# A change to a kernel

A Trainium2 kernel in raw Bass. Each change is traced through the code before it is run; then its result is given, and at the end why.

## The inputs

The reference program's inputs, by name, type and shape:

~~~text
L0_attn_query: float32 [2, 512, 256]
L0_attn_w_q: float32 [256, 2048]
L0_attn_b_q: float32 [2048]
L0_attn_w_k: float32 [256, 2048]
L0_attn_b_k: float32 [2048]
L0_attn_w_v: float32 [256, 2048]
L0_attn_b_v: float32 [2048]
L0_attn_w_o: float32 [2048, 256]
L0_attn_b_o: float32 [256]
L0_ffn_wg_router: float32 [32, 256]
L0_ffn_w_gate: float32 [32, 256, 176]
L0_ffn_w_up: float32 [32, 256, 176]
L0_ffn_w_down: float32 [32, 176, 256]
L0_ffn_ws_gate: float32 [256, 352]
L0_ffn_ws_up: float32 [256, 352]
L0_ffn_ws_down: float32 [352, 256]
L0_c: float32 [2, 256]
L0_wmod: float32 [256, 1536]
L1_attn_Wq: float32 [192, 256]
L1_attn_Wk: float32 [192, 256]
L1_attn_Wv: float32 [384, 256]
L1_attn_Wa: float32 [6, 256]
L1_attn_Wb: float32 [6, 256]
L1_attn_A_log: float32 [6]
L1_attn_dt_bias: float32 [6]
L1_attn_conv_q_w: float32 [192, 1, 4]
L1_attn_conv_k_w: float32 [192, 1, 4]
L1_attn_conv_v_w: float32 [384, 1, 4]
L1_attn_Wg: float32 [384, 256]
L1_attn_norm_w: float32 [64]
L1_attn_Wo: float32 [256, 384]
L1_ffn_gate_w: float32 [32, 256]
L1_ffn_w_gate_up: float32 [32, 256, 352]
L1_ffn_w_down: float32 [32, 176, 256]
L1_ffn_ws_gate_up: float32 [256, 704]
L1_ffn_ws_down: float32 [352, 256]
L1_c: float32 [2, 256]
L1_wmod: float32 [256, 1536]
~~~

## The kernel

This version passes the check below. Parts that the changes do not touch are left out, as marked.

~~~python
from contextlib import ExitStack, contextmanager
import numpy as np
import concourse.bass as bass
import concourse.mybir as mybir
F32 = mybir.dt.float32
# ... lines 6 to 11 stand in the diff
P = 128
B, T, D = 2, 512, 256
TOK = B * T
NT = TOK // P
TB = T // P
KT = D // P
NMOD = 6 * D
HEADS, HD = 16, 128
SCALE = float(HD) ** -0.5
E, TOPK, F = 32, 6, 176
FH = F // 2
FS = 2 * F
HOTS = 4
EARLY = 3
FS_CHUNKS = [(0, 128), (128, 128), (256, 96)]
CAP = [2 * (TOK * TOPK // E), 48]
GROUPS, GTOP = 8, 3
ROUTE_SCALE = 16.0
SLOTS = 384
SB = SLOTS // P
DH, DK, DV = 6, 32, 64
QKV = DH * (2 * DK + DV)
CH = 96
NCH = QKV // CH
TAPS = 4
LEVELS = [2, 4, 8, 16, 32, 64]
NEG = -1.0e30
CF = {}
_at = 0
for _n, _w in (("ident", P), ("after", P), ("upto", P), ("ones", DK), ("base0", E), ("base1", E),
               ("token", NT), ("lev", (len(LEVELS) + 1) * P)):
    CF[_n] = (_at, _at + _w)
    _at += _w
CF_W = _at
CB = {}
_at = 0
for _n, _w in (("ident", P), ("future", P), ("past", P), ("before", P), ("ones", P), ("iota", P)):
    CB[_n] = (_at, _at + _w)
    _at += _w
CB_W = _at
def constants():
    i = np.arange(P)
    cf = np.zeros((P, CF_W), np.float32)
    cf[:, slice(*CF["ident"])] = np.eye(P)
    cf[:, slice(*CF["after"])] = i[:, None] > i[None, :]
    cf[:, slice(*CF["upto"])] = i[:, None] <= i[None, :]
    cf[:, slice(*CF["ones"])] = 1.0
    for n in (0, 1):
        cf[:, slice(*CF[f"base{n}"])] = (np.arange(E) * CAP[n] - E * CAP[n])[None, :]
    cf[:, slice(*CF["token"])] = i[:, None] + P * np.arange(NT)[None, :]
    at = CF["lev"][0]
    for s in [1] + LEVELS:
        j, k = i[:, None], i[None, :]
        cf[:, at:at + P] = (j // (2 * s) == k // (2 * s)) & (j // s % 2 == 0) & (k // s % 2 == 1)
        at += P
    cb = np.zeros((P, CB_W), np.float32)
    cb[:, slice(*CB["ident"])] = np.eye(P)
    cb[:, slice(*CB["future"])] = np.where(i[None, :] > i[:, None], NEG, 0.0)
    cb[:, slice(*CB["past"])] = np.where(i[None, :] < i[:, None], NEG, 0.0)
    cb[:, slice(*CB["before"])] = i[:, None] < i[None, :]
    cb[:, slice(*CB["ones"])] = 1.0
    cb[:, slice(*CB["iota"])] = i[None, :]
    return cf, cb.astype(mybir.dt.np(BF16))
SEMS = []
@contextmanager
def stage(nc, *names, gathers=0):
    NAMES["stage"] = NAMES.get("stage", 0) + 1
    guards = [nc.semaphore(f"{n}_s{NAMES['stage']}") for n in names]
    sems = [g.__enter__() for g in guards]
    SEMS.append((gathers, guards, sems))
    yield sems
def renew(nc):
    with nc.Block() as block:
        @block.sync
        def _(sp):
            for n, _, sems in SEMS:
                for s in sems[n:]:
# ... lines 89 to 104 left out
class Modulation:
    NAMES = ["c_in", "silu_done", "rep_done", "rows_full", "rows_used"]
    FILLS = [(b, c) for b in range(B) for c in range(NMOD // 512)]
    def __init__(self, nc, k, ctx, sems, layer):
        self.nc, self.k, self.layer = nc, k, layer
        self.c_in, self.silu_done, self.rep_done, self.rows_full, self.rows_used = sems
# ... lines 111 to 117 left out
    def scalar_silu(self, act):
        act.wait_ge(self.c_in, 32)
        self.nc.scalar.activation(self.ct[:], self.ct[:], ACT.Silu).then_inc(self.silu_done, 1)
# ... lines 121 to 132 left out
    def scalar_rows(self, act):
        for n, (b, c) in enumerate(self.FILLS):
            act.wait_ge(self.rows_full, n + 1)
            self.nc.scalar.copy(self.k.mod[:, self.layer, b, 512 * c:512 * c + 512],
# ... lines 137 to 148 left out
class Norm:
    NAMES = ["moments", "root", "shaped", "scaled", "hT_full", "hT_used"]
    def __init__(self, nc, k, ctx, sems, layer, shift, banks):
        self.nc, self.k, self.layer, self.shift, self.banks = nc, k, layer, shift, banks
        self.moments, self.root, self.shaped, self.scaled, self.hT_full, self.hT_used = sems
# ... lines 154 to 156 left out
    def vector_moments(self, step, half):
# ... lines 158 to 164 left out
        s = slice(half * TB, (half + 1) * TB)
        v.tensor_scalar_add(self.rt[:, s], self.mv[:, s, 1], 1e-5).then_inc(self.moments, 1)
    def scalar_root(self, act, half):
        s = slice(half * TB, (half + 1) * TB)
        act.wait_ge(self.moments, half + 1)
        self.nc.scalar.activation(self.rt[:, s], self.rt[:, s], ACT.Sqrt).then_inc(self.root, 1)
    def vector_scale(self, dve, step, half):
        v, k = self.nc.vector, self.k
        s = slice(half * TB, (half + 1) * TB)
# ... lines 174 to 176 left out
        for t in tiles:
            last = v.tensor_scalar(k.h[:, t], k.x[:, t], self.mv[:, t, 0:1], self.rt[:, t:t + 1],
                                   ALU.subtract, ALU.mult)
# ... lines 180 to 194 left out
        for kt in range(KT):
# ... lines 196 to 202 left out
    def scalar_evacuate(self, act, half):
        for kt in range(KT):
            act.wait_ge(self.hT_full, half * KT + kt + 1)
            self.nc.scalar.copy(self.k.hT[:, kt, half * T:(half + 1) * T],
# ... lines 207 to 248 left out
def attention_stage(nc, k, attn):
    names = ["w0_in", "w1_in", "bias_in", "pj0_full", "pj1_full", "pj0_used", "pj1_used", "s_full", "max_done",
             "p_done", "sums_inv", "p_scaled", "t0_full", "t1_full", "t0_used", "t1_used", "o_full", "o_used"]
    with stage(nc, *names) as sems, ExitStack() as ctx:
        (w0_in, w1_in, bias_in, pj0_full, pj1_full, pj0_used, pj1_used, s_full, max_done, p_done, sums_inv,
         p_scaled, t0_full, t1_full, t0_used, t1_used, o_full, o_used) = sems
        w_in = [w0_in, w1_in]
        pj_full, pj_used = [pj0_full, pj1_full], [pj0_used, pj1_used]
        def sb(name, shape, dt=F32):
            return ctx.enter_context(sbuf(nc, name, shape, dt))
# ... lines 259 to 272 left out
        with nc.Block() as block:
            @block.sync
            def _(sp):
                sp.dma_start(bias[:], k.ins["b_qkv"]).then_inc(bias_in, 16)
                for h in range(2):
                    sp.dma_start(w[:, h], k.ins["w_qkv"][h]).then_inc(w_in[h], 16)
                def load(h, slot):
                    sp.wait_ge(pj_full[1], 3 * (h - 1))
                    sp.dma_start(w[:, slot], k.ins["w_qkv"][bass.ds(h, 1)].rearrange("o p a b c -> (o p) a b c")
                                 ).then_inc(w_in[slot], 16)
# ... lines 283 to 286 left out
            def _(pe):
                pe.wait_ge(bias_in, 16)
                fill = [0, 0]
                def project(h, slot, parts, banks=(0, 1)):
                    if "q" in parts:
                        pe.wait_ge(w_in[slot], 8 * (h - slot) + 16)
# ... lines 293 to 311 left out
                def scores(h, slot, b):
                    u = 2 * h + b
                    pe.wait_ge(pj_used[b], 3 * h + 2)
                    for n, tiles in enumerate(s_banks):
                        if not (isinstance(u, int) and u == 0):
                            pe.wait_ge(p_done, 3 * u + n - 2)
                        for q, col in tiles:
                            nk = (q + 1) * P
                            nc.tensor.matmul(k.ps[:, S0 + n, col:col + nk],
                                             qT[:, slot, b * T + q * P:b * T + (q + 1) * P],
                                             kT[:, slot, b * T:b * T + nk], start=True, stop=False)
                            last = nc.tensor.matmul(k.ps[:, S0 + n, col + nk - P:col + nk], k.identb, k.future,
# ... lines 324 to 381 left out
            def _(dve):
# ... lines 383 to 388 left out
                def maxima(h, b):
                    u = 2 * h + b
                    for n, tiles in enumerate(s_banks):
                        dve.wait_ge(s_full, 3 * u + n + 1)
                        for q, col in tiles:
                            last = nc.vector.tensor_reduce(nmax[:, b, q:q + 1], k.ps[:, S0 + n, col:col + (q + 1) * P],
# ... lines 395 to 416 left out
                dve.sem_inc(t0_used, 1)
# ... lines 418 to 437 left out
            def _(act):
# ... lines 439 to 444 left out
                def evac_v(h, slot, b):
                    act.wait_ge(pj_full[b], 3 * h + 3)
                    nc.scalar.copy(v[:, slot, b * TB:(b + 1) * TB].rearrange("p t d -> p (t d)"),
                                   k.ps[:, PJ + b, :]).then_inc(pj_used[b], 1)
                def exponentials(h, b):
# ... lines 450 to 452 left out
                    for n, tiles in enumerate(s_banks):
                        act.wait_ge(max_done, 3 * u + n + 1)
                        for q, col in tiles:
                            last = nc.scalar.activation(pr[:, b, at[q][0]:at[q][1]],
                                                        k.ps[:, S0 + n, col:col + (q + 1) * P], ACT.Exp,
                                                        bias=nmax[:, b, q:q + 1], accum_out=sums[:, b, q:q + 1])
                        last.then_inc(p_done, 1)
                def evac_t1(h, b):
                    act.wait_ge(t1_full, 2 * h + b + 1)
                    nc.scalar.copy(pt[:, b, 512:1024], k.ps[:, T0 + 1, :]).then_inc(t1_used, 1)
# ... lines 463 to 480 left out
                act.sem_inc(t1_used, 1)
                act.sem_inc(o_used, 1)
# ... lines 483 to 491 left out
class AttentionOut:
    NAMES = ["b_in", "y_full", "y_used"]
    def __init__(self, nc, k, ctx, sems, attn, wo):
        self.nc, self.k, self.attn, self.wo = nc, k, attn, wo
        self.b_in, self.y_full, self.y_used = sems
# ... lines 497 to 500 left out
    def tensor_tile(self, pe, t, bank):
# ... lines 502 to 509 left out
        last.then_inc(self.y_full, 1)
    def vector_tile(self, dve, step, t, bank):
# ... lines 512 to 514 left out
        dve.wait_ge(self.y_full, t + 1)
        step(v.tensor_tensor(y, k.ps[:, bank, 0:D], self.bo[:], ALU.add))
        dve.sem_inc(self.y_used, 1)
# ... lines 518 to 527 left out
class DeltaOut:
    NAMES = ["w_in", "n_in", "sq_done", "sum_done", "root_done", "w_done", "og_done", "t_full", "t_used", "y_full",
             "y_used"]
    NJ = DH * DV // P
    def __init__(self, nc, k, ctx, sems, gate, o_all):
        self.nc, self.k, self.gate, self.o_all = nc, k, gate, o_all
        (self.w_in, self.n_in, self.sq_done, self.sum_done, self.root_done, self.w_done, self.og_done, self.t_full,
         self.t_used, self.y_full, self.y_used) = sems
        def sb(name, shape):
            return ctx.enter_context(sbuf(nc, name, shape, F32))
# ... lines 538 to 543 left out
    def sync_loads(self, sp):
        sp.dma_start(self.wo[:], self.k.ins["w_o1"]).then_inc(self.w_in, 16)
        for i in range(P // DV):
            sp.dma_start(self.nw[i * DV:(i + 1) * DV, :], self.k.ins["norm_w"].unsqueeze(1)).then_inc(self.n_in, 16)
    def gpsimd_before(self, pool):
        g_ = self.nc.gpsimd
        for t in range(NT):
            g_.tensor_tensor(self.o_all[:, t], self.o_all[:, t], self.gate[:, t], ALU.mult).then_inc(self.sq_done, 1)
            pool.wait_ge(self.sq_done, 2 * t + 1)
            g_.tensor_tensor(self.sq[:, t], self.o_all[:, t], self.o_all[:, t], ALU.mult).then_inc(self.sq_done, 1)
    def vector_before(self, dve, step, half):
        v, ms = self.nc.vector, self.ms[:, half * TB:(half + 1) * TB]
        if half == 0:
            dve.wait_ge(self.w_in, 16)
# ... lines 558 to 573 left out
    def scalar_tile(self, act, t):
        act.wait_ge(self.t_full, t + 1)
        if t >= 2:
            act.wait_ge(self.y_full, t - 1)
        self.nc.scalar.copy(self.ogT[:, t % 2].rearrange("p j t -> p (j t)"),
# ... lines 579 to 587 left out
    def tensor_tile(self, pe, t, bank):
# ... lines 589 to 599 left out
        last.then_inc(self.y_full, 1)
    def vector_tile(self, dve, step, t, bank):
        v, k, y = self.nc.vector, self.k, self.y[:, t % 2]
        dve.wait_ge(self.y_full, t + 1)
        step(v.tensor_tensor(y, k.ps[:, bank, 0:D], k.mod[:, 1, t // TB, 2 * D:3 * D], ALU.mult))
        dve.sem_inc(self.y_used, 1)
        step(v.tensor_tensor(k.x[:, t], k.x[:, t], y, ALU.add))
def route_stage(nc, k, n, h_dram, Residual, *residual_buffers):
    cap, trash, na = CAP[n], E * CAP[n], E * CAP[n] // P
    HIT, OUT = 10.0, -1.0e4
    TAKEN, NONE = 3.0e38, -3.0e38
    names = ["w_in", "logits_full", "key_done", "exp_done", "sel_done", "place_full", "hot_b_done", "hot_a_done",
             "rhs_done", "hot_used", "dve_step", "ws_in", "gu_full", "gate_done", "act_done",
             "y_full", "y_done", "h_out"]
    with stage(nc, *names) as sems, stage(nc, *Norm.NAMES) as norm_sems, \
            stage(nc, *Residual.NAMES) as residual_sems, ExitStack() as ctx:
        (w_in, logits_full, key_done, exp_done, sel_done, place_full, hot_b_done, hot_a_done, rhs_done,
         hot_used, dve_step, ws_in, gu_full, gate_done, act_done, y_full, y_done, h_out) = sems
        def sb(name, shape, dt=F32):
            return ctx.enter_context(sbuf(nc, name, shape, dt))
# ... lines 620 to 641 left out
        wgu = sb("wsgu", [P, KT, 2, FS])
        wd = sb("wsd", [P, 3, D])
        gate = sb("sgate", [P, 2, T])
        up = sb("sup", [P, 2, T])
        ac = sb("sact", [P, 3, TOK])
        iota = k.cb[:, slice(*CB["iota"])]
        before, ones = k.cb[:, slice(*CB["before"])], k.cb[:, slice(*CB["ones"])]
        LOGITS, TABLE, GUB, YB = 0, 1, 2, 6
# ... lines 650 to 652 left out
        with nc.Block() as block:
            @block.sync
            def _(sp):
                residual.sync_loads(sp)
                sp.dma_start(wr[:], k.ins[f"router{n}"]).then_inc(w_in, 16)
                sp.dma_start(wgu[:], k.ins[f"ws_gu{n}"]).then_inc(ws_in, 16)
                for c, (at, w) in enumerate(FS_CHUNKS):
                    sp.dma_start(wd[0:w, c], k.ins[f"ws_down{n}"][at:at + w, :]).then_inc(ws_in, 16)
# ... lines 661 to 664 left out
            def _(pe):
                def shared_gate_up(m):
                    half, c, at, w = units[m]
                    if m >= 2:
                        pe.wait_ge(gate_done, m - 1)
                    for gu in range(2):
                        for kt in range(KT):
                            last = nc.tensor.matmul(k.ps[0:w, GUB + 2 * (m % 2) + gu, :], wgu[:, kt, gu, at:at + w],
                                                    k.hT[:, kt, half * T:(half + 1) * T],
                                                    start=kt == 0, stop=kt == KT - 1)
                    last.then_inc(gu_full, 1)
                def shared_down(t):
                    pe.wait_ge(act_done, 3 * (t // TB + 1))
                    if t < 2:
                        pe.wait_ge(residual.y_used, NT)
                    else:
                        pe.wait_ge(y_done, t - 1)
                    for c, (at, w) in enumerate(FS_CHUNKS):
                        last = nc.tensor.matmul(k.ps[:, YB + t % 2, 0:D], ac[0:w, c, t * P:(t + 1) * P], wd[0:w, c],
                                                start=c == 0, stop=c == 2)
                    last.then_inc(y_full, 1)
                for t in range(NT):
                    residual.tensor_tile(pe, t, YB + t % 2)
# ... lines 688 to 695 left out
                pe.wait_ge(w_in, 16)
# ... lines 697 to 721 left out
            def _(act):
                def shared_act(m):
                    half, c, at, w = units[m]
                    act.wait_ge(gu_full, m + 1)
                    if m >= 2:
                        act.wait_ge(act_done, m - 1)
                    nc.scalar.copy(up[0:w, m % 2], k.ps[0:w, GUB + 2 * (m % 2) + 1, :])
                    nc.scalar.activation(gate[0:w, m % 2], k.ps[0:w, GUB + 2 * (m % 2), :], ACT.Silu
                                         ).then_inc(gate_done, 1)
# ... lines 731 to 745 left out
                for t in range(NT):
                    act.wait_ge(y_full, t + 1)
                    nc.scalar.copy(k.sh[:, t], k.ps[:, YB + t % 2, 0:D]).then_inc(y_done, 1)
# ... lines 749 to 755 left out
            def _(pool):
# ... lines 757 to 759 left out
                for m, (half, c, at, w) in enumerate(units):
                    pool.wait_ge(gate_done, m + 1)
                    nc.gpsimd.tensor_tensor(ac[0:w, c, half * T:(half + 1) * T], gate[0:w, m % 2], up[0:w, m % 2],
                                            ALU.mult).then_inc(act_done, 1)
            @block.vector
            def _(dve):
# ... lines 766 to 771 left out
                for half in range(2):
                    for t in range(half * TB, (half + 1) * TB):
                        residual.vector_tile(dve, step, t, YB + t % 2)
# ... lines 775 to 777 left out
                step(v.tensor_copy(lg[:], k.ps[:, LOGITS, 0:NT * E].rearrange("p (t e) -> p t e", e=E)))
                if n == 1:
                    step(v.tensor_reduce(gx[:, :, 0:GROUPS], lg[:].rearrange("p t (g e) -> p t g e", g=GROUPS),
                                         axis=X, op=ALU.max))
                    for t in range(NT):
                        last = v.max(gm[:, t], gx[:, t, 0:GROUPS])
                    step(last)
                    step(v.memset(gm[:, :, GTOP:8], NONE))
                    for t in range(NT):
                        last = v.match_replace(gx[:, t], gm[:, t], gx[:, t], TAKEN)
                    step(last)
                    step(v.tensor_scalar(gx[:], gx[:], 1.0e38, None, ALU.is_ge))
                    step(v.tensor_tensor(lg[:].rearrange("p t (g e) -> p t g e", g=GROUPS),
                                         lg[:].rearrange("p t (g e) -> p t g e", g=GROUPS),
                                         gx[:, :, 0:GROUPS].unsqueeze(3).broadcast_to([P, NT, GROUPS, E // GROUPS]),
                                         ALU.mult))
                step(v.tensor_reduce(mx[:], lg[:], axis=X, op=ALU.max))
                step(v.tensor_tensor(lg[:], lg[:], mx[:].unsqueeze(2).broadcast_to([P, NT, E]), ALU.subtract))
                v.tensor_scalar_max(key[:, :, 0:E], lg[:], -88.0).then_inc(key_done, 1)
                dve.wait_ge(key_done, 1)
                for t in range(NT):
                    last = v.max(m8[:, t], key[:, t, 0:E])
                step(last)
                step(v.memset(m8[:, :, TOPK:8], OUT))
                for t in range(NT):
                    last = v.match_replace(rep[:, t], m8[:, t], key[:, t], HIT)
                step(last)
                step(v.tensor_scalar(sel[:], rep[:, :, 0:E], HIT / 2, None, ALU.is_ge))
                v.tensor_copy(selb[:], sel[:]).then_inc(sel_done, 1)
                dve.wait_ge(exp_done, 1)
                step(v.tensor_reduce(z[:], ex[:], axis=X, op=ALU.add))
                step(v.reciprocal(z[:], z[:]))
                step(v.tensor_tensor(ex[:], ex[:], z[:].unsqueeze(2).broadcast_to([P, NT, E]), ALU.mult))
                step(v.tensor_tensor(ex[:], ex[:], sel[:], ALU.mult))
                if n == 0:
                    step(v.tensor_reduce(z[:], ex[:], axis=X, op=ALU.add))
                    step(v.tensor_scalar_add(z[:], z[:], 1e-20))
                    step(v.reciprocal(z[:], z[:]))
                    step(v.tensor_tensor(ex[:], ex[:], z[:].unsqueeze(2).broadcast_to([P, NT, E]), ALU.mult))
                else:
                    step(v.tensor_scalar(ex[:], ex[:], ROUTE_SCALE, None, ALU.mult))
                dve.wait_ge(place_full, 1)
                place = k.ps[:, LOGITS, 0:NT * E].rearrange("p (t e) -> p t e", e=E)
                base = k.cf[:, slice(*CF[f"base{n}"])].unsqueeze(1).broadcast_to([P, NT, E])
                step(v.tensor_scalar(valid[:], place, float(cap), None, ALU.is_lt))
                step(v.tensor_tensor(ex[:], ex[:], valid[:], ALU.mult))
                step(v.tensor_tensor(sv[:], place, base, ALU.add))
                step(v.tensor_tensor(sv[:], sv[:], valid[:], ALU.mult))
                step(v.scalar_tensor_tensor(sv[:], sv[:], float(trash + 1), sel[:], ALU.add, ALU.mult))
                step(v.tensor_scalar_add(sv[:], sv[:], -1.0))
                for t in range(NT):
                    last = v.max(s8[:, t], sv[:, t])
                step(last)
                top = s8[:, :, 0:TOPK]
                step(v.tensor_scalar(ai[:], top, -63.5, 1.0 / P, ALU.add, ALU.mult))
                step(v.tensor_copy(af[:], ai[:]))
                step(v.scalar_tensor_tensor(bf[:], af[:], -float(P), top, ALU.mult, ALU.add))
                for t in range(NT):
                    if t >= HOTS:
                        dve.wait_ge(hot_used, t - HOTS + 1)
                        dve.wait_ge(rhs_done, t - HOTS + 1)
                    v.tensor_tensor(hot_a[:, t % HOTS], iota[:, 0:na].unsqueeze(1).broadcast_to([P, TOPK, na]),
                                    af[:, t].unsqueeze(2).broadcast_to([P, TOPK, na]), ALU.is_equal
                                    ).then_inc(hot_a_done, 1)
                    v.tensor_tensor(hot_b[:, t % HOTS], iota.unsqueeze(1).broadcast_to([P, TOPK, P]),
                                    bf[:, t].unsqueeze(2).broadcast_to([P, TOPK, P]), ALU.is_equal
                                    ).then_inc(hot_b_done, 1)
                step(v.tensor_copy(k.slot[:], top))
                step(v.tensor_tensor(eq[:], sv[:].unsqueeze(2).broadcast_to([P, NT, TOPK, E]),
                                     top.unsqueeze(3).broadcast_to([P, NT, TOPK, E]), ALU.is_equal))
                step(v.tensor_tensor(eq[:], eq[:], ex[:].unsqueeze(2).broadcast_to([P, NT, TOPK, E]), ALU.mult))
# ... lines 849 to 857 stand in the diff
    WS = 4
# ... lines 859 to 884 stand in the diff
                def load(e, slot):
                    sp.dma_start(wgu[:, slot], k.ins[f"w_gu{n}"][bass.ds(e, 1)]
                                 .rearrange("o p a b c -> (o p) a b c")).then_inc(w_in[slot], 16)
                    sp.dma_start(wd[:, slot], k.ins[f"w_down{n}"][bass.ds(e, 1)]
                                 .rearrange("o p a b -> (o p) a b")).then_inc(w_in[slot], 16)
                for e in range(WS):
# ... lines 891 to 897 stand in the diff
                nc.gpsimd.memset(zero[:], 0.0).then_inc(zero_done, 1)
                def gather(g, slot):
                    nc.gpsimd.tensor_copy(ids[:, slot], k.table[:, bass.ds(g * SB, SB)]).then_inc(ids_done, 1)
                    pool.wait_ge(ids_done, g + 1)
                    pool.sem_inc(ids_seen, 1)
                    for s in range(SB):
                        nc.gpsimd.indirect_dma_start(
                            out=xe[:, slot, s], out_offset=None, in_=h_dram,
                            in_offset=bass.IndirectOffsetOnAxis(ap=ids[:, slot, s:s + 1], axis=0),
                        ).then_inc(x_in[slot], 16)
                for g in range(XS):
# ... lines 909 to 949 stand in the diff
                        transpose(turn, i + 2)
                    if per > 1 and i == U - 1:
                        if not last:
                            transpose(turn, GU)
                        down(turn, i)
                    if not (last and i == U - 1):
                        gate_up(turn, i + 1)
                    if not (per > 1 and i == U - 1):
                        down(turn, i)
                for j in range(XS):
                    transpose(0, j)
                gate_up(0, 0)
                with pe.Fori(0, turns - 1) as turn:
                    for i in range(U):
                        step(turn, i, False)
                for i in range(U):
                    step(turns - 1, i, True)
            @block.scalar
            def _(act):
                def output(turn, i):
                    e, slot = turn * U + i, i % 2
# ... lines 971 to 993 stand in the diff
                    if per > 1 and i == U - 1 and not last:
                        slots_on_chip(turn, GU)
# ... lines 996 to 1002 stand in the diff
                    for i in range(U):
                        step(turn, i, False)
                for i in range(U):
                    step(turns - 1, i, True)
                for s in y_out:
                    act.wait_ge(s, 16 + 16 * E // 2)
# ... lines 1009 to 1023 stand in the diff
                    if per > 1 and i == U - 1 and not last:
# ... lines 1025 to 1031 stand in the diff
                    for i in range(U):
                        step(turn, i, False)
                for i in range(U):
                    step(turns - 1, i, True)
class Combine:
    NAMES = ["g0_in", "g1_in", "g2_in", "g3_in", "tile_done"]
    BUFS = 4
    def __init__(self, nc, k, ctx, sems, n, y_dram):
        self.nc, self.k, self.n, self.y_dram = nc, k, n, y_dram
        self.g_in, self.tile_done = sems[:self.BUFS], sems[self.BUFS]
        self.rows = ctx.enter_context(sbuf(nc, "rows", [P, self.BUFS, TOPK, D], F32))
        self.acc = ctx.enter_context(sbuf(nc, "acc", [P, 2, D], F32))
    def gpsimd_tile(self, pool, t):
        if t >= self.BUFS:
            pool.wait_ge(self.tile_done, t - self.BUFS + 1)
        for c in range(TOPK):
            self.nc.gpsimd.indirect_dma_start(
                out=self.rows[:, t % self.BUFS, c], out_offset=None, in_=self.y_dram,
                in_offset=bass.IndirectOffsetOnAxis(ap=self.k.slot[:, t, c:c + 1], axis=0),
            ).then_inc(self.g_in[t % self.BUFS], 16)
    def vector_tile(self, dve, step, t):
        v, k, acc = self.nc.vector, self.k, self.acc[:, t % 2]
        dve.wait_ge(self.g_in[t % self.BUFS], 16 * TOPK * (t // self.BUFS + 1))
        for c in range(TOPK):
            step(v.scalar_tensor_tensor(acc, self.rows[:, t % self.BUFS, c], k.wk[:, t, c:c + 1],
                                        k.sh[:, t] if c == 0 else acc, ALU.mult, ALU.add))
        step(v.tensor_tensor(acc, acc, k.mod[:, self.n, t // TB, 5 * D:6 * D], ALU.mult))
        step(v.tensor_tensor(k.x[:, t], k.x[:, t], acc, ALU.add))
        dve.sem_inc(self.tile_done, 1)
def last_stage(nc, k, y_dram, out):
    with stage(nc, *Combine.NAMES, gathers=Combine.BUFS) as sems, stage(nc, "dve_step", "out_done") as (
            dve_step, out_done), ExitStack() as ctx:
        combine = Combine(nc, k, ctx, sems, 1, y_dram)
        with nc.Block() as block:
            @block.gpsimd
            def _(pool):
                for t in range(NT):
                    combine.gpsimd_tile(pool, t)
            @block.vector
            def _(dve):
                step = Steps(dve, dve_step)
                for t in range(NT):
                    combine.vector_tile(dve, step, t)
            @block.sync
            def _(sp):
                for t in range(NT):
                    sp.wait_ge(combine.tile_done, t + 1)
                    sp.dma_start(out[:, t], k.x[:, t]).then_inc(out_done, 16)
                sp.wait_ge(out_done, 16 * NT)
SK, SKB, SQ, SQG, SKBG, SKE, SVB = range(7)
def delta_project_stage(nc, k, y_dram, qkv, gate, g, scl, tot):
    names = ["w_in", "v_in", "ab_full", "x0_full", "x1_full", "x0_used", "x1_used", "tap_done", "conv_done", "t_full", "t_used",
             "gate_full", "gate_used", "abs_done", "exp_done", "sig_done", "sq_done", "root_done", "g_done",
             "cum_full", "cum_done", "dve_step"]
    with stage(nc, *names) as sems, stage(nc, *Combine.NAMES, gathers=Combine.BUFS) as combine_sems, \
            stage(nc, *Modulation.NAMES) as mod_sems, stage(nc, *Norm.NAMES) as norm_sems, ExitStack() as ctx:
        (w_in, v_in, ab_full, x0_full, x1_full, x0_used, x1_used, tap_done, conv_done, t_full, t_used, gate_full, gate_used,
         abs_done, exp_done, sig_done, sq_done, root_done, g_done, cum_full, cum_done, dve_step) = sems
        x_full, x_used = [x0_full, x1_full], [x0_used, x1_used]
        def sb(name, shape, dt=F32):
            return ctx.enter_context(sbuf(nc, name, shape, dt))
        NGAB = DH * DV + 2 * DH
        wq = sb("wq", [P, KT, QKV])
        wg = sb("wg", [P, KT, NGAB])
        cw = sb("cw", [CH, NCH, TAPS])
        al = sb("al", [P, 2, DH])
        cv = sb("cv", [CH, 2, T])
        ab = sb("ab", [P, NT, 2 * DH])
        xa = sb("xa", [P, NT, DH])
        u = sb("u", [P, NT, DH])
        s = sb("s", [P, NT, DH])
        s2 = sb("s2", [P, NT, DH])
# ... lines 1104 to 1111 left out
        with nc.Block() as block:
            @block.sync
            def _(sp):
                sp.dma_start(wg[:], k.ins["w_gab"]).then_inc(w_in, 16)
                sp.dma_start(wq[:], k.ins["w_qkv1"]).then_inc(w_in, 16)
# ... lines 1117 to 1120 left out
            def _(pe):
# ... lines 1122 to 1145 left out
                pe.wait_ge(w_in, 32)
# ... lines 1147 to 1168 left out
                nc.tensor.matmul(k.ps[:, CUM, 0:n], k.cf[:, slice(*CF["upto"])], gf, start=True, stop=True)
                nc.tensor.matmul(k.ps[:, CUM, n:2 * n], k.cf[:, slice(*CF["after"])], gf, start=True, stop=True)
                nc.tensor.matmul(k.ps[0:DK, CUM, 2 * n:3 * n], k.cf[:, slice(*CF["ones"])], gf,
# ... lines 1172 to 1180 left out
            def _(act):
# ... lines 1182 to 1188 left out
                def convolved(m):
                    b, c = divmod(m, NCH)
                    act.wait_ge(t_full, m + 1)
                    nc.scalar.activation(qkv[:, b * TB:(b + 1) * TB, c * CH:(c + 1) * CH],
                                         k.ps[:, TBK + m % 2, 0:TB * CH].rearrange("p (t c) -> p t c", c=CH),
                                         ACT.Silu).then_inc(t_used, 1)
# ... lines 1195 to 1198 left out
                for half in range(2):
# ... lines 1200 to 1202 left out
                    for m in range(half * NCH, (half + 1) * NCH):
# ... lines 1204 to 1206 left out
                        if m % 2:
                            t = m // 2
                            act.wait_ge(gate_full, t + 1)
                            nc.scalar.activation(gate[:, t], k.ps[:, GB + t % 2, 0:DH * DV], ACT.Silu
# ... lines 1211 to 1226 left out
            def _(dve):
                step = Steps(dve, dve_step)
                v = nc.vector
                def convolve(m):
# ... lines 1231 to 1240 left out
                    dve.sem_inc(x_used[m % 2], 1)
# ... lines 1242 to 1293 left out
def delta_stage(nc, k, qkv, g, scl, tot, o_all):
# ... lines 1295 to 1303 left out
    with stage(nc, *names) as sems, ExitStack() as ctx:
        per = len(names) // B
        (l_full, l_used, r_full, r_used, prep_done, decay_done, y_done, lev_done, pool_step, s_step, s_zero) = (
            [sems[b * per + i] for b in range(B)] for i in range(per))
        def sb(name, shape, dt=F32):
            return [ctx.enter_context(sbuf(nc, f"{name}{b}", shape, dt)) for b in range(B)]
# ... lines 1310 to 1337 left out
        with nc.Block() as block:
            @block.gpsimd
            def _(pool):
# ... lines 1341 to 1362 left out
                def first(c, b):
# ... lines 1364 to 1367 left out
                    g_.tensor_tensor(y, k.identf.unsqueeze(1).broadcast_to([P, DH, P]), y,
                                     ALU.subtract).then_inc(y_done[b], 1)
# ... lines 1370 to 1383 left out
            def _(pe):
# ... lines 1385 to 1399 left out
                with pe.Fori(0, TB) as c:
# ... lines 1401 to 1406 left out
                    for b in range(B):
                        pe.wait_ge(decay_done[b], c + 1)
                        left_free(c, b, L_D)
                        for h in range(DH):
                            nc.tensor.matmul(at_head(b, 0, h), gs[b][:, h], k.cf[:, slice(*CF["upto"])],
                                             start=True, stop=False)
                            last = nc.tensor.matmul(at_head(b, 0, h), k.identb, k.cb[:, slice(*CB["past"])],
# ... lines 1414 to 1428 left out
                    for b in range(B):
                        right_free(c, b, R_X0)
                        pe.wait_ge(y_done[b], c + 1)
# ... lines 1432 to 1486 left out
            def _(act):
# ... lines 1488 to 1493 left out
                for b in range(B):
                    act.sem_inc(l_used[b], 1)
                    act.sem_inc(r_used[b], 1)
# ... lines 1497 to 1516 left out
            def _(dve):
                v = nc.vector
                with dve.Fori(0, TB) as c:
                    for b in range(B):
                        dve.wait_ge(l_used[b], c * NLF + 1)
                        gt = g[:, bass.ds(c + b * TB, 1)].rearrange("p o h -> p (o h)").unsqueeze(2)
                        v.tensor_tensor(gs[b], k.cf[:, slice(*CF["after"])].unsqueeze(1).broadcast_to([P, DH, P]),
# ... lines 1524 to 1531 left out
                    for i in range(NL):
                        for b in range(B):
                            if i < NL - 1:
                                dve.wait_ge(r_full[b], c * NRF + R_XP + i + 1)
                                v.tensor_tensor(xx[b][:], xx[b][:], pair(b, 1), ALU.subtract).then_inc(r_used[b], 1)
                            dve.wait_ge(l_full[b], c * NLF + L_P + 2 * i + 2)
                            v.tensor_tensor(yy[b][:], yy[b][:], pair(b, 0), ALU.subtract).then_inc(l_used[b], 1)
                    for b in range(B):
                        dve.wait_ge(r_full[b], c * NRF + R_DELTA + 1)
                        v.tensor_tensor(de[b][:].rearrange("p (a h) d -> p a h d", a=2), w1[b][:, :, :, 0:DV],
                                        k.ps[:, bank(b, 1), 0:DH * DV].rearrange("p (a h d) -> p a h d", a=2, d=DV),
                                        ALU.subtract).then_inc(r_used[b], 1)
# ... lines 1544 to 1554 left out
def build(nc, ins, out):
# ... lines 1556 to 1560 left out
    with ctx:
        def sb(name, shape, dt=F32):
            return ctx.enter_context(sbuf(nc, name, shape, dt))
        k.ps = ctx.enter_context(nc.psum_tensor("ps", [P, 8, 512], F32))
# ... lines 1565 to 1570 left out
        k.identf = k.cf[:, slice(*CF["ident"])]
        k.identb = k.cb[:, slice(*CB["ident"])]
        k.future = k.cb[:, slice(*CB["future"])]
        k.sh = sb("sh", [P, NT, D])
        k.slot = sb("slot", [P, NT, TOPK], I32)
# ... lines 1576 to 1592 left out
        with ExitStack() as scope:
            def buf(name, shape):
                return scope.enter_context(sbuf(nc, name, shape))
            gate = buf("gate_act", [P, NT, DH * DV])
# ... lines 1597 to 1600 left out
            with sbuf(nc, "qkv", [P, NT, QKV]) as qkv:
                delta_project_stage(nc, k, y_dram[0], qkv, gate, g, scl, tot)
                delta_stage(nc, k, qkv, g, scl, tot, o_all)
            route_stage(nc, k, 1, h_dram, DeltaOut, gate, o_all)
# ... lines 1605 to 1607 left out
def layouts(a):
    g = {name: np.asarray(v) for name, v in a.items()}
    def rows(m, p=P):
# ... lines 1611 to 1613 left out
    o["x"] = rows(g["L0_attn_query"].reshape(TOK, D))
    for n in (0, 1):
        o[f"c{n}"] = rows(g[f"L{n}_c"].T)
        o[f"wmod{n}"] = rows(g[f"L{n}_wmod"])
# ... lines 1618 to 1620 left out
    o["w_o"] = rows(g["L0_attn_w_o"])
    o["b_o"] = g["L0_attn_b_o"]
    o["router0"] = rows(g["L0_ffn_wg_router"].T)
    o["router1"] = rows(g["L1_ffn_gate_w"].T)
    gu0 = np.stack([g["L0_ffn_w_gate"], g["L0_ffn_w_up"]], 2)
    gu1 = g["L1_ffn_w_gate_up"].reshape(E, D, 2, F)
    for n, gu in ((0, gu0), (1, gu1)):
        o[f"w_gu{n}"] = np.ascontiguousarray(gu.reshape(E, KT, P, 2, F).transpose(0, 2, 1, 3, 4))
        wd = g[f"L{n}_ffn_w_down"]
        o[f"w_down{n}"] = np.ascontiguousarray(wd.reshape(E, 2, FH, D).transpose(0, 2, 1, 3))
        o[f"ws_down{n}"] = g[f"L{n}_ffn_ws_down"]
    o["ws_gu0"] = rows(np.stack([g["L0_ffn_ws_gate"], g["L0_ffn_ws_up"]], 1))
    o["ws_gu1"] = rows(g["L1_ffn_ws_gate_up"].reshape(D, 2, FS))
    o["w_qkv1"] = rows(np.concatenate([g["L1_attn_Wq"], g["L1_attn_Wk"], g["L1_attn_Wv"]]).T)
    o["w_gab"] = rows(np.concatenate([g["L1_attn_Wg"], g["L1_attn_Wa"], g["L1_attn_Wb"]]).T)
    conv = np.concatenate([g["L1_attn_conv_q_w"], g["L1_attn_conv_k_w"], g["L1_attn_conv_v_w"]])[:, 0]
    o["conv"] = rows(conv, CH)
    o["A_log"], o["dt_bias"], o["norm_w"] = g["L1_attn_A_log"], g["L1_attn_dt_bias"], g["L1_attn_norm_w"]
    o["w_o1"] = rows(g["L1_attn_Wo"].T)
# ... lines 1640 to 1652 left out
~~~

## The check

Each version is built for the chip and then run in the instruction-level simulator with its race detector on. The run must end, and the outputs must be finite and agree with the reference within bounds. A version can fail by a data race, a semaphore race, a deadlock, NaN or inf, wrong values, a read of memory that it has not written, or a refusal by the build. The simulator fills memory that was never written with NaN and refuses most reads of bytes that still belong to an earlier tile.

## Change 1, to the kernel above

~~~diff
--- before.py
+++ after.py
@@ -6,6 +6,7 @@
 BF16 = mybir.dt.bfloat16
 F16 = mybir.dt.float16
 I32 = mybir.dt.int32
+F32R = mybir.dt.float32r
 ALU = mybir.AluOpType
 ACT = mybir.ActivationFunctionType
 X = mybir.AxisListType.X
@@ -849,9 +850,14 @@
                 step(v.tensor_reduce(k.wk[:], eq[:], axis=X, op=ALU.add))
                 dve.wait_ge(hot_used, NT)
                 step(v.tensor_copy(k.table[:, 0:na], k.ps[:, TABLE, 0:na]))
+def split_product(nc, out, lhsT, rhs, start, stop):
+    nc.tensor.matmul(out, lhsT[0], rhs[0], start=start, stop=False)
+    nc.tensor.matmul(out, lhsT[0], rhs[1], start=False, stop=False)
+    return nc.tensor.matmul(out, lhsT[1], rhs[0], start=False, stop=stop)
 def expert_stage(nc, k, n, h_dram, y_dram):
     cap = CAP[n]
     per = SLOTS // cap
+    split = per == 1
     U = max(4, per)
     GU = U // per
     XS = min(2, GU)
@@ -859,26 +865,40 @@
     nb = -(-cap // P)
     rows = min(cap, P)
     turns = E // U
-    names = ["x0_in", "x1_in", "w0_in", "w1_in", "w2_in", "w3_in", "ids_done", "xT0_full", "xT1_full", "xT0_used",
-             "xT1_used", "gu_full", "gate_done", "act_done", "y_full", "y_done", "y0_out", "y1_out", "zero_done", "zero_out",
-             "ids_seen"]
+    names = ["x0_in", "x1_in", "w0_in", "w1_in", "w2_in", "w3_in", "ids_done", "ids_seen", "xT_full", "xT_high",
+             "xT0_used", "xT1_used", "w_high", "w_used", "gu_full", "gate_done", "prod_done", "ac_high", "act_done",
+             "y_full", "y_done", "y0_out", "y1_out", "zero_done", "zero_out"]
     with stage(nc, *names, gathers=2) as sems, ExitStack() as ctx:
-        (x0_in, x1_in, w0_in, w1_in, w2_in, w3_in, ids_done, xT0_full, xT1_full, xT0_used, xT1_used, gu_full,
-         gate_done, act_done, y_full, y_done, y0_out, y1_out, zero_done, zero_out, ids_seen) = sems
+        (x0_in, x1_in, w0_in, w1_in, w2_in, w3_in, ids_done, ids_seen, xT_full, xT_high, xT0_used, xT1_used, w_high,
+         w_used, gu_full, gate_done, prod_done, ac_high, act_done, y_full, y_done, y0_out, y1_out, zero_done,
+         zero_out) = sems
         w_in, x_in, y_out = [w0_in, w1_in, w2_in, w3_in], [x0_in, x1_in], [y0_out, y1_out]
-        xT_full, xT_used = [xT0_full, xT1_full], [xT0_used, xT1_used]
+        xT_used = [xT0_used] if split else [xT0_used, xT1_used]
         def sb(name, shape, dt=F32):
             return ctx.enter_context(sbuf(nc, name, shape, dt))
         wgu = sb("wgu", [P, WS, KT, 2, F])
         wd = sb("wd", [FH, WS, 2, D])
         ids = sb("ids", [P, XS, SB], I32)
         xe = sb("xe", [P, XS, SB, D])
-        xT = sb("xT", [P, XS, KT, SLOTS])
-        gate = sb("gate", [FH, 2, cap])
-        ac = sb("ac", [FH, 2, 2, cap])
+        gate = sb("gate", [FH, 2, 2, cap])
+        if split:
+            wgu_s = sb("wgu_s", [P, 2, 2, KT, 2, F], F32R)
+            wd_s = sb("wd_s", [FH, 2, 2, 2, D], F32R)
+            xT_s = sb("xT_s", [P, XS, 2, KT, SLOTS], F32R)
+            prod = sb("prod", [FH, 2, cap])
+            ac_s = sb("ac_s", [FH, 2, 2, 2, cap], F32R)
+        else:
+            xT = sb("xT", [P, XS, KT, SLOTS])
+            ac = sb("ac", [FH, 2, 2, cap])
         ye = sb("ye", [P, 2, nb, D])
         zero = sb("zero", [1, D])
         XT, GUB, YB = 0, 2, 6
+        Y_AHEAD = 1 if split else 2
+        A_AHEAD = 0 if split else 2
+        def gate_up_at(i, gu, p=slice(0, FH)):
+            if split:
+                return k.ps[p, GUB + 2 * gu:GUB + 2 * gu + 2, 0:cap]
+            return k.ps[p, GUB + i % 4, 2 * gu * cap:2 * (gu + 1) * cap].rearrange("p (f c) -> p f c", f=2)
         with nc.Block() as block:
             @block.sync
             def _(sp):
@@ -891,7 +911,7 @@
                     load(e, e)
                 with sp.Fori(1, E // WS) as turn:
                     for s in range(WS):
-                        sp.wait_ge(y_full, WS * turn + (s - WS + 1))
+                        sp.wait_ge(w_used if split else y_full, WS * turn + (s - WS + 1))
                         load(WS * turn + s, s)
             @block.gpsimd
             def _(pool):
@@ -909,41 +929,56 @@
                     gather(g, g)
                 with pool.Fori(1, E // per // XS) as turn:
                     for s in range(XS):
-                        pool.wait_ge(xT_full[1], XS * turn + (s - XS + 1))
+                        pool.wait_ge(xT_full, XS * turn + (s - XS + 1))
                         gather(XS * turn + s, s)
             @block.tensor
             def _(pe):
                 def transpose(turn, j):
                     g, slot = turn * GU + j, j % XS
                     pe.wait_ge(x_in[slot], turn * (16 * SB * GU // XS) + 16 * SB * (j // XS + 1))
+                    for used in xT_used:
+                        pe.wait_ge(used, g + 1)
                     for kt in range(KT):
-                        pe.wait_ge(xT_used[kt], g + 1)
                         for s in range(SB):
                             last = nc.tensor.transpose(k.ps[:, XT + kt, s * P:(s + 1) * P],
                                                        xe[:, slot, s, kt * P:(kt + 1) * P], k.identf)
-                        last.then_inc(xT_full[kt], 1)
+                    last.then_inc(xT_full, 1)
                 def gate_up(turn, i):
                     g, slot, col = turn * GU + i // per, (i // per) % XS, (i % per) * cap
-                    pe.wait_ge(w_in[i % WS], turn * (32 * U // WS) + 32 * (i // WS + 1))
-                    for kt in range(KT):
-                        pe.wait_ge(xT_used[kt], g + 2)
-                    pe.wait_ge(act_done, turn * U + i + 1)
+                    if split:
+                        pe.wait_ge(w_used, turn * U + i + 1)
+                        pe.wait_ge(prod_done, turn * U + i + 1)
+                    else:
+                        pe.wait_ge(w_in[i % WS], turn * (32 * U // WS) + 32 * (i // WS + 1))
+                    for used in xT_used:
+                        pe.wait_ge(used, g + 2)
                     for gu in range(2):
                         for f in range(2):
+                            out, fs = gate_up_at(i, gu)[:, f], slice(f * FH, (f + 1) * FH)
                             for kt in range(KT):
-                                last = nc.tensor.matmul(k.ps[0:FH, GUB + 2 * gu + f, 0:cap],
-                                                        wgu[:, i % WS, kt, gu, f * FH:(f + 1) * FH],
-                                                        xT[:, slot, kt, col:col + cap],
-                                                        start=kt == 0, stop=kt == KT - 1)
+                                if split:
+                                    last = split_product(nc, out, [wgu_s[:, i % 2, part, kt, gu, fs] for part in range(2)],
+                                                         [xT_s[:, slot, part, kt] for part in range(2)],
+                                                         kt == 0, kt == KT - 1)
+                                else:
+                                    last = nc.tensor.matmul(out, wgu[:, i % WS, kt, gu, fs],
+                                                            xT[:, slot, kt, col:col + cap],
+                                                            start=kt == 0, stop=kt == KT - 1)
                     last.then_inc(gu_full, 1)
                 def down(turn, i):
-                    pe.wait_ge(act_done, turn * U + i + 2)
+                    pe.wait_ge(act_done, turn * U + i + A_AHEAD + 1)
                     pe.wait_ge(y_done, turn * U + i + 1)
                     for s in range(nb):
+                        out, cs = k.ps[0:rows, YB + s // 2, (s % 2) * D:(s % 2 + 1) * D], slice(s * P, s * P + rows)
+                        if not split:
+                            out = k.ps[0:rows, YB + i % 2, 0:D]
                         for f in range(2):
-                            last = nc.tensor.matmul(k.ps[0:rows, YB + s // 2, (s % 2) * D:(s % 2 + 1) * D],
-                                                    ac[:, i % 2, f, s * P:s * P + rows], wd[:, i % WS, f],
-                                                    start=f == 0, stop=f == 1)
+                            if split:
+                                last = split_product(nc, out, [ac_s[:, i % 2, part, f, cs] for part in range(2)],
+                                                     [wd_s[:, i % 2, part, f] for part in range(2)], f == 0, f == 1)
+                            else:
+                                last = nc.tensor.matmul(out, ac[:, i % 2, f, cs], wd[:, i % WS, f],
+                                                        start=f == 0, stop=f == 1)
                     last.then_inc(y_full, 1)
                 def step(turn, i, last):
                     if per == 1 and not (last and i + 2 >= U):
@@ -971,23 +1006,39 @@
                     act.wait_ge(y_out[slot], turn * (8 * U) + 16 * (i // 2 + 1))
                     act.wait_ge(y_full, e + 1)
                     yf = ye[0:rows, slot].rearrange("p b d -> p (b d)")
-                    pf = k.ps[0:rows, YB:YB + 2, :].rearrange("p b d -> p (b d)")
-                    nc.scalar.copy(yf, pf[:, 0:nb * D]).then_inc(y_done, 1)
-                    act.wait_ge(y_done, e + 2)
+                    if split:
+                        pf = k.ps[0:rows, YB:YB + 2, :].rearrange("p b d -> p (b d)")[:, 0:nb * D]
+                    else:
+                        pf = k.ps[0:rows, YB + i % 2, 0:D]
+                    nc.scalar.copy(yf, pf).then_inc(y_done, 1)
+                    act.wait_ge(y_done, e + Y_AHEAD + 1)
                     act.dma_start(y_dram[bass.ds(e * cap, cap), :].rearrange("(s p) d -> p s d", p=rows),
                                   ye[0:rows, slot]).then_inc(y_out[slot], 16)
                 act.wait_ge(zero_done, 1)
                 act.dma_start(y_dram[E * cap:E * cap + 1, :], zero[:]).then_inc(zero_out, 16)
-                act.sem_inc(xT_used[1], 1)
-                act.sem_inc(y_done, 1)
+                act.sem_inc(y_done, Y_AHEAD)
                 for s in y_out:
                     act.sem_inc(s, 16)
+                if not split:
+                    act.sem_inc(xT1_used, 1)
                 def slots_on_chip(turn, j):
-                    act.wait_ge(xT_full[1], turn * GU + j + 1)
-                    nc.scalar.copy(xT[:, j % XS, 1], k.ps[:, XT + 1, 0:SLOTS]).then_inc(xT_used[1], 1)
+                    act.wait_ge(xT_full, turn * GU + j + 1)
+                    if split:
+                        nc.scalar.copy(xT_s[:, j % XS, 0], k.ps[:, XT:XT + 2, 0:SLOTS]).then_inc(xT_high, 1)
+                    else:
+                        nc.scalar.copy(xT[:, j % XS, 1], k.ps[:, XT + 1, 0:SLOTS]).then_inc(xT1_used, 1)
+                def weights_high(turn, i):
+                    act.wait_ge(w_in[i % WS], turn * (32 * U // WS) + 32 * (i // WS + 1))
+                    nc.scalar.copy(wgu_s[:, i % 2, 0], wgu[:, i % WS])
+                    nc.scalar.copy(wd_s[:, i % 2, 0], wd[:, i % WS]).then_inc(w_high, 1)
                 def gate_of(turn, i):
                     act.wait_ge(gu_full, turn * U + i + 1)
-                    nc.scalar.activation(gate[:], k.ps[0:FH, GUB:GUB + 2, 0:cap], ACT.Silu).then_inc(gate_done, 1)
+                    if not split:
+                        act.wait_ge(act_done, turn * U + i + 1)
+                    nc.scalar.activation(gate[:, i % 2], gate_up_at(i, 0), ACT.Silu).then_inc(gate_done, 1)
+                    if split:
+                        act.wait_ge(prod_done, turn * U + i + 2)
+                        nc.scalar.copy(ac_s[:, i % 2, 0], prod[:]).then_inc(ac_high, 1)
                 def step(turn, i, last):
                     if per == 1 and not (last and i + 2 >= U):
                         slots_on_chip(turn, i + 2)
@@ -996,7 +1047,11 @@
                     if not (last and i == U - 1):
                         gate_of(turn, i + 1)
                     output(turn, i)
+                    if split and not (last and i + 2 >= U):
+                        weights_high(turn, i + 2)
                 for j in range(XS):
+                    if split:
+                        weights_high(0, j)
                     slots_on_chip(0, j)
                 gate_of(0, 0)
                 with act.Fori(0, turns - 1) as turn:
@@ -1009,15 +1064,33 @@
                 act.wait_ge(zero_out, 16)
             @block.vector
             def _(dve):
-                dve.sem_inc(xT_used[0], 1)
-                dve.sem_inc(act_done, 1)
+                v = nc.vector
+                dve.sem_inc(xT0_used, 1)
+                if split:
+                    dve.sem_inc(prod_done, 1)
+                else:
+                    dve.sem_inc(act_done, A_AHEAD)
+                def low(out, whole, high):
+                    return v.tensor_tensor(out, whole, high.bitcast(F32), ALU.subtract)
                 def slots_on_chip(turn, j):
-                    dve.wait_ge(xT_full[0], turn * GU + j + 1)
-                    nc.vector.tensor_copy(xT[:, j % XS, 0], k.ps[:, XT, 0:SLOTS]).then_inc(xT_used[0], 1)
+                    if split:
+                        dve.wait_ge(xT_high, turn * GU + j + 1)
+                        low(xT_s[:, j % XS, 1], k.ps[:, XT:XT + 2, 0:SLOTS], xT_s[:, j % XS, 0]).then_inc(xT0_used, 1)
+                    else:
+                        dve.wait_ge(xT_full, turn * GU + j + 1)
+                        v.tensor_copy(xT[:, j % XS, 0], k.ps[:, XT, 0:SLOTS]).then_inc(xT0_used, 1)
+                def weights_low(turn, i):
+                    dve.wait_ge(w_high, turn * U + i + 1)
+                    low(wgu_s[:, i % 2, 1], wgu[:, i % WS], wgu_s[:, i % 2, 0])
+                    low(wd_s[:, i % 2, 1], wd[:, i % WS], wd_s[:, i % 2, 0]).then_inc(w_used, 1)
                 def act_of(turn, i):
                     dve.wait_ge(gate_done, turn * U + i + 1)
-                    nc.vector.tensor_tensor(ac[:, i % 2], gate[:], k.ps[0:FH, GUB + 2:GUB + 4, 0:cap],
-                                            ALU.mult).then_inc(act_done, 1)
+                    if split:
+                        v.tensor_tensor(prod[:], gate[:, i % 2], gate_up_at(i, 1), ALU.mult).then_inc(prod_done, 1)
+                        dve.wait_ge(ac_high, turn * U + i + 1)
+                        low(ac_s[:, i % 2, 1], prod[:], ac_s[:, i % 2, 0]).then_inc(act_done, 1)
+                    else:
+                        v.tensor_tensor(ac[:, i % 2], gate[:, i % 2], gate_up_at(i, 1), ALU.mult).then_inc(act_done, 1)
                 def step(turn, i, last):
                     if per == 1 and not (last and i + 2 >= U):
                         slots_on_chip(turn, i + 2)
@@ -1025,7 +1098,11 @@
                         slots_on_chip(turn, GU)
                     if not (last and i == U - 1):
                         act_of(turn, i + 1)
+                    if split and not (last and i + 2 >= U):
+                        weights_low(turn, i + 2)
                 for j in range(XS):
+                    if split:
+                        weights_low(0, j)
                     slots_on_chip(0, j)
                 act_of(0, 0)
                 with dve.Fori(0, turns - 1) as turn:
~~~

### Trace

1. Hunks in order.
   - Constants: `F32R` is added.
   - `split_product`: three matmuls into one output.
   - `expert_stage` head: `split`, a new semaphore list (26 names), new SBUF `wgu_s`, `wd_s`, `xT_s`, `prod`, `ac_s`, a double `gate`, and `gate_up_at` with `Y_AHEAD`, `A_AHEAD`.
   - Sync: `load` waits on `w_used` or `y_full`.
   - Pool: `gather` waits on one `xT_full`.
   - Tensor: `transpose`, `gate_up`, `down` (banks 0-1, 2-5, 6-7).
   - Scalar: `output`, initial increments, `slots_on_chip`, `weights_high`, `gate_of`.
   - Vector: `low`, `slots_on_chip`, `weights_low`, `act_of`.

2. Constants. For n=0: cap 384, per 1, `split` true, U=GU=4, XS=2, nb=3, rows 128, turns 8. For n=1: cap 48, per 8, split false, U=8, GU=1, XS=1, nb=1, rows 48, turns 4. The first two names are still `x0_in`, `x1_in`, which matches `gathers=2`. The unpacking order matches the list, 26 against 26.

3. Space, n=0: 11264 (wgu) + 8192 + 24 + 6144 (xe) + 6144 (gate) + 11264 + 8192 + 12288 (xT_s) + 3072 + 12288 (ac_s) + 6144 + 1024 is about 86 KB. The persistent tensors visible (x, h, sh, hT, mod, constants) add well under 80 KB. The limit is far off.

4. Shapes and operands, split. `xT_s[:, j % XS, 0]` is [128,2,384], against `k.ps[:, XT:XT + 2, 0:SLOTS]` [128,2,384]. `wgu_s[:, i % 2, 0]` is [128,2,2,176], as is `wgu[:, i % WS]`. `wd_s[:, i % 2, 0]` is [88,2,256], as is `wd[:, i % WS]`. `low` has at most one PSUM input, so the Trainium skill's PSUM rule on two PSUM tensor inputs is kept. Both matmul operands are float32r and are written as float32r by a compute engine; the outputs are fp32, 384 or 256 columns, each within one bank. Every SBUF input starts at partition 0, so the two-input quadrant hazard does not arise.

5. Arithmetic of `split_product`: high·high, high·low, low·high. The low part is `whole - high`, with high read through `bitcast(F32)`. The dropped low·low term is second order. Only the first of the three has `start`, so the later ones accumulate. The transposes stay F32. The skill does not give float32r's width, so the residual error cannot be bounded here.

6. Does a group's `start` harm another in the same bank? For n=1, all four (gu, f) groups now lie in bank 2+i%4, at columns 0-47, 48-95, 96-143 and 144-191. `start` clears bits over the whole bank, but each group has both kt matmuls issued before the next begins, and data stay. Closed by the loop order `for gu`, `for f`, `for kt`. In `down` for n=0, s=0 and s=1 share bank 6 and are sequential as well.

7. Split weights. Loads 0-3 are unconditional. `weights_high(0, j)` waits on `w_in[j]` for 32; for turn 0, i+2=4 it waits on `w_in[0]` ≥ 64, which is load 4. Load 4 waits on `w_used` ≥ 1, met by `weights_low(0)`, which itself follows `w_high` ≥ 1, so both readers of `wgu` slot 0 are finished. Last: expert 31 has turn 7, i=3 and waits on `w_in[3]` ≥ 256, eight loads of 32. Correct.
   Overwrite of `wgu_s` slot 0 by `weights_high(2)`: it follows `output(0)`, which waited on `y_full` ≥ 1, so gate_up(0) and down(0) are done, since matmuls complete in program order. `weights_low(0)` precedes gate_up(0) through `w_used`. DVE's write of part 1 waits on `w_high` ≥ 3. Ordered.

8. Split inputs. `transpose` g waits on `xT0_used` ≥ g+1; with the initial 1 this means low(g-1) has read banks 0-1, and the ACT copy preceded it via `xT_high`. For g=2, ACT overwrites `xT_s` slot 0 in step 0, after `gate_of(0)` waited on `gu_full` ≥ 1, so gate_up(0) has read it. ACT and DVE both read banks 0-1 but are ordered by `xT_high`. gate_up(g) waits for g+2, the count after low(g). The pool's `xT_full` counts one per transpose group after both kt, so `xe` is free.

9. Split product. gate_up(e) waits on `prod_done` ≥ e+1; with the initial 1 this is prod(e-1), after which banks 2-5 are free, because the Silu read came before `gate_done`. `gate_of(e)` then waits for e+2, prod(e), and copies to `ac_s` part 0. DVE waits on `ac_high` ≥ e+1 before `low`. Does DVE read its own `prod` too soon? The wait on `ac_high` follows ACT's wait on `prod_done`, so the write has landed. The next prod write on DVE follows `ac_high` for the old one, so ACT has read it; the DVE read is earlier on the same queue. `ac_s` slot e%2 was last read by down(e-2), issued before gate_up(e), whose `gu_full` ACT awaited. `gate` slot e%2 was read by prod(e-2), already awaited by ACT.

10. `down(e)` split waits on `act_done` ≥ e+1 with no initial value, hence low(e). `y_done` ≥ e+1 with an initial 1 is output(e-1). `output` waits for e+2 before its DMA, its own copy. Final value 33, wait 31+2=33.

11. Cycle search, split. PE step i: transpose(i+2), gate_up(i+1), down(i). ACT: slots(i+2), gate_of(i+1), output(i), weights_high(i+2). DVE: slots(i+2), act_of(i+1), weights_low(i+2). gate_up(i+1) needs weights_low(i+1), queued at the end of DVE step i-1, whose ACT half needs nothing of PE later than down(i-1). down(i) needs act_of(i), in the previous DVE step. `gate_of` blocks ACT for prod(e), which needs only its own `gate_done` on DVE. No cycle. In the last turn, i=2 and 3 skip slots and weights on ACT and DVE, and PE skips the transposes. Counts end equal.

12. Non-split, n=1: gate_up has lost its `act_done` wait. Can it overwrite bank 2+i%4 early? gate_up(4) rewrites bank 2 last read by act_of(0). PE has issued down(2) before it, and `down` waits on `act_done` ≥ i+3, thus 5, which with the initial 2 means acts 0-2 are done. Closed by `A_AHEAD + 1`. At the turn's end, gate_up(8) follows down(7) and uses bank 2, free since act_of(4).
   `gate_of(2)` waits on `act_done` ≥ 3, act_of(0), so `gate` slot 0 is free; i=0 and 1 pass on the initial 2. `ac` slot 0 is rewritten by act_of(2), after gate_up(2), which follows down(0).

13. Non-split outputs: bank 6+i%2. down(2) waits on `y_done` ≥ 3, output(0). `output(e)` waits for e+3 before its DMA, its own copy. `ye` slots keep `y_out`: at turn 1, i=0 the wait is 64, which is 16 plus three outputs only if three were issued; turn 0 issued four on slot 0 (i=0,2,4,6), giving 80 after all four. The required 8·8+16·1 is 80, not 64; corrected, the count is exact.

14. Non-split `xT`: DVE and ACT copy banks 0 and 1 separately after the single `xT_full`; PE's next transpose waits on both used counts. The overwrite at i=7 follows gate_of(7) and act_of(7), so all gate_ups of the turn have finished. `y_full` still guards the weight slots there.

15. Semaphores: ten more over both stages. The visible lists come to roughly 175; the exact total cannot be formed because some stage lists are left out. Each compute semaphore is raised by one engine, and its initial increments come first on that engine.

16. Weighing. Every reuse closes with an exact count, and the operands look legal. The riskiest access is the n=1 rewrite of gate/up banks without its own wait, closed by `pe.wait_ge(act_done, turn * U + i + A_AHEAD + 1)` in the preceding `down`. Remaining doubt lies in float32r rounding and how the builder treats it. The forecast is a pass.

Verdict before the run: it passes the check (chance of passing: 84 in 100).

### Result

The version failed with a data race.

~~~text
RaceCondition: Single-core race (core 0)
WRITE(prod) without proper synchronization with prior op READ(prod) which is DVE instruction #437, but this WRITE is only synchronized with DVE instructions through #436.
Prior Instruction I-2844 : DVE TensorTensor wait:S[ac_high_s8]>=1 out=[dt.float32r@ac_s_set+768:[[3072, 88], [1, 768]]] in=[dt.float32@prod_set:[[768, 88], [1, 768]], dt.float32@ac_s_set:[[3072, 88], [1, 768]]] op=AluOpType.subtract  update:S[act_done_s8]++1
Current Instruction I-2859 : DVE TensorTensor wait:S[gate_done_s8]>=R[DVE_tmp_2856] out=[dt.float32@prod_set:[[768, 88], [1, 768]]] in=[dt.float32@gate_set+768:[[1536, 88], [1, 768]], dt.float32@ps_set+2048:[[4096, 88], [512, 2], [1, 384]]] op=AluOpType.mult  update:S[prod_done_s8]++1
~~~

## Trying a fix

The message names two Vector instructions. I-2844, `low` in `act_of`, reads `prod` as #437 and raises `act_done`; I-2859, the next `prod[:]` multiply, overwrites it while ordered only through #436. Its `gate_done` wait reaches back to the old multiply because `gate_of` waits on `prod_done` before raising `ac_high`. Nothing returns from `low`, which starts after that. Step 9 lets queue order cover this pair; the detector does not. The split `v.tensor_tensor(prod[:], ...)` with its single buffer set the fault off. A repair must wait for `low` to complete before `prod` is rewritten. `act_done` has no initial value here, so `low(e)` makes it e+1: waiting for that directly after `low` covers every later multiply without a zero count. The other new split buffers get their ordering back through another engine.

~~~diff
--- before.py
+++ after.py
@@ -1090,4 +1090,5 @@
                         dve.wait_ge(ac_high, turn * U + i + 1)
                         low(ac_s[:, i % 2, 1], prod[:], ac_s[:, i % 2, 0]).then_inc(act_done, 1)
+                        dve.wait_ge(act_done, turn * U + i + 1)
                     else:
                         v.tensor_tensor(ac[:, i % 2], gate[:, i % 2], gate_up_at(i, 1), ALU.mult).then_inc(act_done, 1)
~~~

After the added wait, the next multiply is ordered behind the completed read of `prod`. The count is exact: one `low` per expert, no initial increment, and expert e waits for e+1. The wait needs only the instruction just issued, so it adds no cycle, semaphore or space. What remains is a fault that the early stop hid, such as float32r accuracy or an ordering in the second expert stage. The recounted reuses close, so a pass is likely. Chance of passing: 85 in 100.

The patched version passed the check.

The run confirms that the added wait closes this race and that no further fault stops the check; the patched version was not run on a chip. The patch is a cure. It orders a little early: DVE also waits before a following `weights_low` or `slots_on_chip`, neither of which touches `prod`. Only the next multiply needs the wait.

## Why change 1 failed

The rule, from the message: a DVE write over an earlier DVE read needs a semaphore path or an explicit drain, and queue order is neither. Before the change `act_of` wrote `ac` and DVE never read it back.

Harm on a chip is unclear. The Trainium skill gives VectorE a strict FIFO queue, but its Vector page lets an unheld op start early; the hazard it measures there is read-after-write.

The trace in hindsight. Step 9 went wrong. It reached the exact pair, `low` reading `prod[:]` and the next multiply writing it, and closed it with "the DVE read is earlier on the same queue".

The same step had just asked for a semaphore for DVE's read after its own write, and found one in `ac_high`. The reverse direction needed the same question. In the failing `act_of` DVE never waits on `act_done`, the only semaphore that `low` raises there.

Step 16 repeated the error with "Every reuse closes with an exact count". Step 13 made a false start with 64 and corrected it to 80. The 86 KB total of step 3 and the counts of steps 7 and 12 hold on recount. The name count of steps 1 and 2 does not: the new list has 25 names, not 26, against 21 before, so step 15 should have said eight more semaphores over both stages, not ten. Neither slip bears on the race.

To carry over. When a change adds a buffer that one engine writes, reads and then writes again, find a semaphore raised by the last read, or by a later compute instruction on that engine, and check that the next write waits on it, directly or through another engine, or that an explicit drain stands between the two. In this checker, place on the DVE queue does not count.
